# Splitting the last pair's final quarter-product, its squared norm and its residual into column halves, with the partial sum moved to the vector engine

A Trainium2 kernel in raw Bass, reviewed for correctness before it was run.

## The reference

~~~python
import numpy as np
import jax
import jax.numpy as jnp
def _softmax(x, axis=-1):
    return jax.nn.softmax(x, axis=axis)
def _gelu(x):
    return jax.nn.gelu(x, approximate=True)
def _silu(x):
    return jax.nn.silu(x)
def _sigmoid(x):
    return jax.nn.sigmoid(x)
def _layernorm(x, axis=-1, eps=1e-05):
    m = jnp.mean(x, axis=axis, keepdims=True)
    v = jnp.var(x, axis=axis, keepdims=True)
    return (x - m) / jnp.sqrt(v + eps)
def _scatter_add(tgt, idx, src, axis=0):
    return tgt.at[idx].add(src)
def _segment_sum(src, seg, n):
    return jax.ops.segment_sum(src, seg, n)
kernel_name = 'mk_adaln_ffn_d1_seqx_r4_145234'
def setup_inputs(seed: int=0):
    np.random.seed(seed)
    _w = jnp.asarray
    def _rec_inputs():
        import jax
        import jax.numpy as jnp
        _rk = jax.random.key(seed)
        x = -7.109e-05 + 0.9999 * jax.random.normal(jax.random.fold_in(_rk, 1), (128, 64, 1024), jnp.float32)
        _lenS = 64 - jax.random.randint(jax.random.fold_in(_rk, 7), (128,), 0, max(1, 64 // 4) + 1, jnp.int32)
        _lenS2 = 64 - jax.random.randint(jax.random.fold_in(_rk, 8), (128,), 0, max(1, 64 // 4) + 1, jnp.int32)
        itok_B_0_15 = jax.random.randint(jax.random.fold_in(_rk, 11), (128,), 0, 16, jnp.int32)
        return (x, itok_B_0_15)
    x, itok_B_0_15 = _rec_inputs()
    def _L0_cond_setup():
        import jax, jax.numpy as jnp
        import numpy as np
        NUM_CONDITIONS = 16
        IN_CH = 64
        OUT_CH = 64
        B = 64
        T = 1024
        key = jax.random.key(seed)
        k_x, k_w, k_c = jax.random.split(key, 3)
        x = jax.random.normal(k_x, (B, IN_CH, T), dtype=jnp.float32)
        bound = float(np.sqrt(6.0 / IN_CH))
        weights = jax.random.uniform(k_w, (NUM_CONDITIONS, IN_CH, OUT_CH), dtype=jnp.float32, minval=-bound, maxval=bound)
        condition = jax.random.randint(k_c, (B,), 0, NUM_CONDITIONS, dtype=jnp.int64)
        return {'x': x, 'weights': weights, 'condition': condition}
    _L0_cond_all = _L0_cond_setup()
    _L0_cond_in = {k: v for k, v in _L0_cond_all.items() if k in ('weights',)}
    del _L0_cond_all
    def _L0_ffn_setup():
        import jax, jax.numpy as jnp
        import numpy as np
        C_CLAMP = 0.5
        EPS = 1e-06
        key = jax.random.key(seed)
        ks = jax.random.split(key, 6)
        B_, S, D, O, R, E = (4, 512, 1024, 1024, 16, 8)
        x = jax.random.normal(ks[0], (B_, S, D), dtype=jnp.float32)
        W = jax.random.normal(ks[1], (O, D), dtype=jnp.float32) * (1.0 / np.sqrt(D))
        b = jax.random.normal(ks[2], (O,), dtype=jnp.float32) * 0.01
        A = jax.random.normal(ks[3], (E, D, R), dtype=jnp.float32) * (1.0 / np.sqrt(D))
        Bm = jax.random.normal(ks[4], (E, R, O), dtype=jnp.float32) * (1.0 / np.sqrt(R))
        p_scores = jax.random.uniform(ks[5], (E,), dtype=jnp.float32)
        return {'x': x, 'W': W, 'b': b, 'A': A, 'B': Bm, 'p_scores': p_scores}
    _L0_ffn_all = _L0_ffn_setup()
    _L0_ffn_in = {k: v for k, v in _L0_ffn_all.items() if k in ('W', 'b', 'A', 'B', 'p_scores')}
    del _L0_ffn_all
    return {'x': x, 'itok_B_0_15': itok_B_0_15, 'L0_cond_weights': _L0_cond_in['weights'], 'L0_ffn_W': _L0_ffn_in['W'], 'L0_ffn_b': _L0_ffn_in['b'], 'L0_ffn_A': _L0_ffn_in['A'], 'L0_ffn_B': _L0_ffn_in['B'], 'L0_ffn_p_scores': _L0_ffn_in['p_scores']}
def reference(x, itok_B_0_15, L0_cond_weights, L0_ffn_W, L0_ffn_b, L0_ffn_A, L0_ffn_B, L0_ffn_p_scores):
    import jax
    import jax.numpy as jnp
    def _L0_cond_ref(x, weights, condition):
        import jax, jax.numpy as jnp
        import numpy as np
        NUM_CONDITIONS = 16
        IN_CH = 64
        OUT_CH = 64
        B = 64
        T = 1024
        W = weights[condition]
        return jnp.einsum('bct,bcd->bdt', x, W)
    def _L0_ffn_ref(x, W, b, A, B, p_scores):
        import jax, jax.numpy as jnp
        import numpy as np
        C_CLAMP = 0.5
        EPS = 1e-06
        z = jnp.einsum('bsd,od->bso', x, W) + b
        u = jnp.einsum('bsd,edr->ebsr', x, A)
        m = jnp.einsum('ebsr,ero,e->bso', u, B, p_scores)
        norm_z = jnp.linalg.norm(z, axis=-1, keepdims=True)
        norm_m = jnp.linalg.norm(m, axis=-1, keepdims=True)
        gamma = jnp.minimum(C_CLAMP * norm_z / (norm_m + EPS), 1.0)
        return z + gamma * m
    x = x + _L0_ffn_ref(_L0_cond_ref(x, L0_cond_weights, itok_B_0_15), L0_ffn_W, L0_ffn_b, L0_ffn_A, L0_ffn_B, L0_ffn_p_scores)
    return x
_drawn_inputs = setup_inputs
def setup_inputs(seed=0):
    import zlib
    import numpy as np
    out = dict(_drawn_inputs(seed))
    spreads = {}
    factors = {'L0_ffn_b': 8.0}
    for name, (base, spread) in spreads.items():
        noise = np.random.default_rng([zlib.crc32(name.encode()), seed]).standard_normal(out[name].shape)
        drawn = base * np.exp(spread * noise) if base else spread * noise
        out[name] = jnp.asarray(drawn.astype(out[name].dtype))
    for name, factor in factors.items():
        out[name] = (out[name] * factor).astype(out[name].dtype)
    return out
~~~

## The kernel before

This version passed the check below.

Parts that the change does not touch are left out, as marked.

~~~python
import concourse.bass as bass
from concourse import mybir
from contextlib import ExitStack
def conditioned_clamped_low_rank_linear_kernel(
    nc: bass.Bass,
    x: bass.AP,
    condition: bass.AP,
    cond_w: bass.AP,
    w: bass.AP,
    b: bass.AP,
    a: bass.AP,
    bm: bass.AP,
    p_scores: bass.AP,
    out: bass.AP,
):
    fp32 = mybir.dt.float32
    fp32r = mybir.dt.float32r
    bf16 = mybir.dt.bfloat16
    i32 = mybir.dt.int32
    ALU = mybir.AluOpType
    ACT = mybir.ActivationFunctionType
    B, C, D = x.shape
    E = cond_w.shape[1]
    _, X, R = a.shape
    P = 128
    PER = P // C
    TILES = B // PER
    PAIRS = TILES // 2
    KC = D // P
    HC = KC // 2
    H = D // 2
    XR = X * R
    WARM = 8
    STEPS = PAIRS // 2
    CLAMP, EPS = 0.5, 1e-6
    W11, W21, W22, T1, T2, T3, T4 = range(7)
    W12 = T4
    W_ORDER = (W11, W12, W21, W22)
    T_ORDER = (T4, T2, T1, T3)
    S1, S2, S3, S4 = range(4)
    S_ORDER = (S2, S3, S1, S4)
# ... lines 42 to 47 left out
    with ctx:
        def sb(name, shape, dt):
            return ctx.enter_context(nc.sbuf_tensor(name, shape, dt))
        def pb(name, shape):
            return ctx.enter_context(nc.psum_tensor(name, shape, fp32))
        def sem(name):
            return ctx.enter_context(nc.semaphore(name))
        with ExitStack() as loaded:
            w_hi_raw, w_lo_raw = (loaded.enter_context(nc.sbuf_tensor(name, [P, 7, HC, H], fp32))
                                  for name in ("w_hi_raw", "w_lo_raw"))
            a_lo_raw = loaded.enter_context(nc.sbuf_tensor("a_lo_raw", [P, KC, XR], fp32))
            b_lo_raw = loaded.enter_context(nc.sbuf_tensor("b_lo_raw", [P, D], fp32))
            u_raw = loaded.enter_context(nc.sbuf_tensor("u_raw", [P, 2 * P], fp32))
# ... lines 61 to 64 left out
        u_lo = sb("u_lo", [P, 2 * P], fp32r)
        a_hi = sb("a_hi", [P, KC, XR], fp32r)
        b_hi = sb("b_hi", [P, D], fp32r)
        bias = sb("bias", [P, 3, H], fp32)
        mixer = sb("mixer", [P, 2, P], fp32)
        x_in = sb("x_in", [P, 4, D], fp32)
        y = sb("y", [P, KC, 2, 2 * P], fp32r)
        s_hi = sb("s_hi", [P, 4, HC, P], fp32r)
        s_lo = sb("s_lo", [P, 4, HC, P], fp32r)
        s14 = sb("s14", [P, 2, HC, P], fp32)
        s23 = sb("s23", [P, 2, HC, P], fp32)
        u_hi = sb("u_hi", [P, 2 * P], fp32r)
        z0 = sb("z0", [P, 2, D], fp32)
        z1 = sb("z1", [P, D], fp32)
        squares = sb("squares", [P, D], bf16)
        cond_ids = sb("cond_ids", [1, B], i32)
        stats = sb("stats", [P, 24], fp32)
        half = stats[:, 0:1]
        p_col = stats[:, 1:2]
        table_out = stats[:, 2:3]
        z11_sq, z12_sq = stats[:, 3:4], stats[:, 4:5]
        def stat(n, r):
            return stats[:, 6 + 2 * n + r:7 + 2 * n + r]
        Z_SQ, M_SQ, NORM_Z, NORM_M, TWICE_M, HALF_OVER_M, GAMMA = range(7)
        y_hi, y_lo = y[:, :, 0, :], y[:, :, 1, :]
        lo, up_ = slice(0, H), slice(H, D)
        idle = squares[:, lo]
        raw11 = w_hi_raw[:, T1, :, :]
        raw12 = w_lo_raw[:, T1, :, :]
        raw21 = w_hi_raw[:, T3, :, :]
        raw22 = w_lo_raw[:, T2, :, :]
        raw = {W11: raw11, W12: raw12, W21: raw21, W22: raw22}
        raw_t = {T1: raw12, T2: raw22, T3: w_lo_raw[:, T3, :, :], T4: raw21}
        a_raw = a_lo_raw[:, :, :]
        b_raw = b_lo_raw[:, :]
        mix_ps = pb("mix_ps", [P, 2, H])
        a_ps = pb("a_ps", [P, H])
        b_ps = pb("b_ps", [P, H])
        c_ps = pb("c_ps", [P, H])
        m_ps = pb("m_ps", [P, D])
        u_ps = pb("u_ps", [P, H])
        m_last_ps = mix_ps[:, :, :].rearrange("p h n -> p (h n)")
        x_loaded = [sem(f"x_loaded{s}") for s in range(4)]
        mixer_loaded = [sem(f"mixer_loaded{r}") for r in range(2)]
        out0_stored = sem("out0_stored")
        out1_stored = sem("out1_stored")
        w_loaded = {n: [sem(f"w{name}_{k}_loaded") for k in range(HC)]
                    for n, name in ((W11, "11"), (W12, "12"), (W21, "21"), (W22, "22"))}
# ... lines 113 to 154 left out
        z22_ready = sem("z22_ready")
        z11_squared = sem("z11_squared")
        z12_squared = sem("z12_squared")
        z1_squared = sem("z1_squared")
        m_squared = [sem(f"m{r}_squared") for r in range(2)]
        z0_sum_ready = sem("z0_sum_ready")
        norm_z_ready = [sem(f"norm_z{r}_ready") for r in range(2)]
        norm_m_ready = [sem(f"norm_m{r}_ready") for r in range(2)]
        residual0_ready = sem("residual0_ready")
        residual1_ready = sem("residual1_ready")
        u_done = sem("u_done")
        u_copied = sem("u_copied")
        u_summed = sem("u_summed")
        u_hi_ready = sem("u_hi_ready")
        u_lo_ready = sem("u_lo_ready")
        m_done = [sem(f"m{r}_done") for r in range(2)]
        twice_m_ready = [sem(f"twice_m{r}_ready") for r in range(2)]
        over_m_ready = [sem(f"over_m{r}_ready") for r in range(2)]
        gamma_ready = [sem(f"gamma{r}_ready") for r in range(2)]
        out0_ready = sem("out0_ready")
        out1_ready = sem("out1_ready")
        def steps(engine, step):
            step(0, True, False)
            with engine.Fori(1, STEPS - 1) as i:
                step(i, False, False)
            step(STEPS - 1, False, True)
        def halves(t, h):
            return 2 * t + h + 1
        def s_count(p, n):
            return 4 * (p - 1) + S_ORDER.index(n) + 1
        def w_count(n, k):
            return HC * W_ORDER.index(n) + k + 1
        def t_count(n, g):
            return 2 * T_ORDER.index(n) + g + 1
        def chunks(operand, g):
            return operand[:, 2 * g:2 * g + 2, :]
        def y_part(tile, r, h):
            return tile[:, h * HC:(h + 1) * HC, r * P:(r + 1) * P]
        def mixed(h):
            return mix_ps[:, h, :].rearrange("p (k n) -> p k n", k=HC)
        def mixed_1(h):
            return m_ps[:, h * H:(h + 1) * H].rearrange("p (k n) -> p k n", k=HC)
        def first_condition(engine, t, q):
# ... lines 198 to 207 left out
        def _(sp):
# ... lines 209 to 217 left out
            sp.dma_start(cond_ids[:, :], condition.rearrange("(o n) -> o n", o=1)).then_inc(ids_loaded, 16)
            sp.dma_start(x_in[:, 0, :], x_tiles[0]).then_inc(x_loaded[0], 16)
            sp.wait_ge(mixer_zeroed, 1)
            sp.wait_ge(ids_loaded, 16)
            sp.dma_start(first_mixer(0, 0), cond_block(first_condition(sp, 0, 0))).then_inc(mixer_loaded[0], 16)
            sp.dma_start(x_in[:, 1, :], x_tiles[1]).then_inc(x_loaded[1], 16)
            sp.dma_start(first_mixer(1, 0), cond_block(first_condition(sp, 1, 0))).then_inc(mixer_loaded[1], 16)
            load_w(W11, (2, 3))
# ... lines 226 to 234 left out
            for r in range(2):
                sp.dma_start(x_in[:, 2 + r, :], x_tiles[2 + r]).then_inc(x_loaded[2 + r], 16)
            sp.wait_ge(ids_loaded, 16)
            for r in range(2):
                sp.wait_ge(mix_done, halves(r, 1))
                load_mixer(2 + r, r)
            def step(i, first, last):
                for j in range(2):
# ... lines 243 to 246 left out
                    if first:
                        sp.wait_ge(residual0_ready, 2)
                        sp.dma_start(x_in[:, 0, :], x_tiles[4]).then_inc(x_loaded[0], 16)
                        sp.wait_ge(mix_done, halves(2, 1))
                        load_mixer(4, 0)
# ... lines 252 to 259 left out
                    if not first and not closing:
                        sp.wait_ge(residual0_ready, 2 * p)
                        sp.dma_start(x_in[:, 2 * (1 - j), :], x_tiles[2 * p + 2]
                                     ).then_inc(x_loaded[2 * (1 - j)], 16)
                        load_mixer(2 * p + 2, 0)
                    sp.wait_ge(out0_ready, p)
                    sp.dma_start(out_tiles[2 * p - 2], z0[:, 1 - j, :]).then_inc(out0_stored, 16)
            steps(sp, step)
            for h, c in enumerate((lo, up_)):
                sp.wait_ge(out1_ready, PAIRS + h)
                sp.dma_start(out_tiles[TILES - 1][:, c], z1[:, c]).then_inc(out1_stored, 16)
            sp.wait_ge(out0_ready, PAIRS)
            sp.dma_start(out_tiles[TILES - 2][:, lo], z0[:, 1, lo]).then_inc(out0_stored, 16)
            sp.wait_ge(out0_stored, 16 * (PAIRS + 1))
            sp.wait_ge(out1_stored, 16 * (PAIRS + 1))
        @block.gpsimd
        def _(pool):
            def make_s1(p):
                pool.wait_ge(s2_made, p)
                nc.gpsimd.tensor_tensor(s14[:, 0, :, :], s23[:, 0, :, :], s14[:, 0, :, :], ALU.add).then_inc(s1_made, 1)
            def make_s4(p):
                pool.wait_ge(s2_made, p)
                nc.gpsimd.tensor_tensor(s14[:, 1, :, :], s14[:, 1, :, :], s23[:, 0, :, :],
                                        ALU.subtract).then_inc(s4_made, 1)
            def residual1(p, slot):
                pool.wait_ge(z1_squared, p + 1)
                nc.gpsimd.tensor_tensor(z1[:, :], z1[:, :], x_in[:, slot, :], ALU.add).then_inc(residual1_ready, 1)
            def residual0(p, par, h):
                cols = slice(h * H, (h + 1) * H)
                pool.wait_ge(z12_squared if h else z11_squared, p + 1)
                nc.gpsimd.tensor_tensor(z0[:, par, cols], z0[:, par, cols], x_in[:, 2 * par, cols],
                                        ALU.add).then_inc(residual0_ready, 1)
            def norm_z0(p):
                pool.wait_ge(z11_squared, p + 1)
                pool.wait_ge(z12_squared, p + 1)
                nc.gpsimd.tensor_tensor(stat(Z_SQ, 0), z11_sq, z12_sq, ALU.add).then_inc(z0_sum_ready, 1)
                pool.wait_ge(z0_sum_ready, p + 1)
                nc.gpsimd.tensor_tensor(stat(NORM_Z, 0), stat(Z_SQ, 0), half, ALU.pow).then_inc(norm_z_ready[0], 1)
            def norm_z1(p):
                pool.wait_ge(z1_squared, p + 1)
                nc.gpsimd.tensor_tensor(stat(NORM_Z, 1), stat(Z_SQ, 1), half, ALU.pow).then_inc(norm_z_ready[1], 1)
            def norm_m(p, r):
                pool.wait_ge(m_squared[r], p + 1)
                nc.gpsimd.tensor_tensor(stat(NORM_M, r), stat(M_SQ, r), half, ALU.pow).then_inc(norm_m_ready[r], 1)
            nc.gpsimd.memset(squares[:, :], 0.0).then_inc(idle_set, 1)
            nc.gpsimd.memset(half, 0.5).then_inc(half_set, 1)
            pool.wait_ge(half_set, 1)
            def step(i, first, last):
                for j in range(2):
                    p = 2 * i + j
                    opening = first and j == 0
                    if first and j == 1:
                        norm_z1(0)
                        norm_m(0, 1)
                        norm_z0(0)
                    elif not opening:
                        norm_z1(p - 1)
                        residual1(p - 1, 2 * (1 - j) + 1)
                        norm_m(p - 1, 1)
                        make_s1(p)
                        norm_z0(p - 1)
                        residual0(p - 1, 1 - j, 1)
                        make_s4(p)
                    if not opening:
                        residual0(p, j, 0)
                        norm_m(p - 1, 0)
            steps(pool, step)
            norm_m(PAIRS - 1, 1)
            norm_z1(PAIRS - 1)
            norm_m(PAIRS - 1, 0)
            norm_z0(PAIRS - 1)
        @block.scalar
        def _(act):
            def split_w(n, chunks_of_w=range(HC)):
                for k in chunks_of_w:
                    act.wait_ge(w_loaded[n][k], 16)
                    nc.scalar.copy(w_hi[:, n, k, :], raw[n][:, k, :]).then_inc(w_hi_ready, 1)
            def split_t(n, g):
                act.wait_ge({T1: t1_made, T2: t2_made, T3: t3_made, T4: t4_made}[n], g + 1)
                if n == T4:
                    act.wait_ge(plain_done, 4)
                elif n == T1:
                    act.wait_ge(w_lo_ready, w_count(W11, HC - 1))
                elif n == T3:
                    act.wait_ge(t_lo_ready, t_count(T4, g))
                nc.scalar.copy(chunks(w_hi[:, n, :, :], g), chunks(raw_t[n], g)).then_inc(t_hi_ready, 1)
            def split_y(t, r, h, source=mixed):
                act.wait_ge(mix_done, halves(t, h))
                nc.scalar.copy(y_part(y_hi, r, h), source(h)).then_inc(y_hi_ready, 1)
            def copy_y(p, h, first):
                if not first:
                    act.wait_ge(s_lo_ready, s_count(p - 1, S4 if h else S1))
                nc.scalar.copy(s14[:, h, :, :], mixed(h)).then_inc(y_copied, 1)
            def split_s(p, n, first=False):
                act.wait_ge({S1: s1_made, S2: s2_made, S3: s3_made, S4: s4_made}[n], p)
                if not first:
                    act.wait_ge(p_done[{S1: 5, S2: 6, S3: 7, S4: 3}[n]], p - 1)
                nc.scalar.copy(s_hi[:, n, :, :], s_raw(n)).then_inc(s_hi_ready, 1)
            def copy_u(p, first):
                act.wait_ge(u_done, p + 1)
# ... lines 360 to 365 left out
            def square_z11(p, par, opening):
                act.wait_ge(z11_ready, p + 1)
                if not opening:
                    act.wait_ge(z12_squared, p)
                    act.wait_ge(m_squared[1], p)
                    act.wait_ge(z0_sum_ready, p)
                nc.scalar.activation(squares[:, lo], z0[:, par, lo], ACT.Square,
                                     accum_out=z11_sq).then_inc(z11_squared, 1)
            def square_z12(p, par, before):
                act.wait_ge(z12_ready, p + 1)
                act.wait_ge(before, p + 1)
                nc.scalar.activation(squares[:, lo], z0[:, par, up_], ACT.Square,
                                     accum_out=z12_sq).then_inc(z12_squared, 1)
            def square_z1(p, opening):
                act.wait_ge(z21_ready, p + 1)
                act.wait_ge(z22_ready, p + 1)
                if opening:
                    act.wait_ge(z12_squared, 1)
                else:
                    act.wait_ge(m_squared[0], p)
                    act.wait_ge(norm_z_ready[1], p)
                nc.scalar.activation(squares[:, :], z1[:, :], ACT.Square,
                                     accum_out=stat(Z_SQ, 1)).then_inc(z1_squared, 1)
            def square_m1(p, opening):
                act.wait_ge(m_done[1], p + 1)
# ... lines 391 to 393 left out
                nc.scalar.activation(squares[:, :], m_ps[:, :], ACT.Square,
                                     accum_out=stat(M_SQ, 1)).then_inc(m_squared[1], 1)
            def square_m0(p, first):
                act.wait_ge(m_done[0], p + 1)
                act.wait_ge(z11_squared, p + 2)
                if not first:
                    act.wait_ge(norm_m_ready[0], p)
                nc.scalar.activation(squares[:, :], m_ps[:, :], ACT.Square,
                                     accum_out=stat(M_SQ, 0)).then_inc(m_squared[0], 1)
            act.dma_start(raw11[:, 0, :], w_blocks[W11][0]).then_inc(w_loaded[W11][0], 16)
            act.wait_ge(half_set, 1)
            nc.scalar.activation(table_out, half, ACT.Square).then_inc(table_loaded, 1)
            act.wait_ge(mixer_zeroed, 1)
            act.wait_ge(ids_loaded, 16)
# ... lines 408 to 470 left out
                            split_y(2 * p + 3, 1, h)
                    if not closing:
                        square_z1(p, False)
                        square_m1(p, False)
            steps(act, step)
            act.wait_ge(m_done[1], PAIRS)
            act.wait_ge(m_squared[0], PAIRS - 1)
            act.wait_ge(norm_m_ready[1], PAIRS - 1)
            nc.scalar.activation(squares[:, :], m_ps[:, :], ACT.Square,
                                 accum_out=stat(M_SQ, 1)).then_inc(m_squared[1], 1)
            act.wait_ge(z21_ready, PAIRS)
            act.wait_ge(z22_ready, PAIRS)
            act.wait_ge(m_squared[1], PAIRS)
            act.wait_ge(norm_z_ready[1], PAIRS - 1)
            nc.scalar.activation(squares[:, :], z1[:, :], ACT.Square,
                                 accum_out=stat(Z_SQ, 1)).then_inc(z1_squared, 1)
            act.wait_ge(m_done[0], PAIRS)
            act.wait_ge(z1_squared, PAIRS)
            act.wait_ge(norm_m_ready[0], PAIRS - 1)
            nc.scalar.activation(squares[:, :], m_last_ps, ACT.Square,
                                 accum_out=stat(M_SQ, 0)).then_inc(m_squared[0], 1)
            square_z12(PAIRS - 1, 1, m_squared[0])
            act.wait_ge(out0_ready, PAIRS + 1)
            act.dma_start(out_tiles[TILES - 2][:, up_], z0[:, 1, up_]).then_inc(out0_stored, 16)
        @block.vector
        def _(dve):
            def split_w(n, chunks_of_w=range(HC)):
                for k in chunks_of_w:
                    dve.wait_ge(w_hi_ready, w_count(n, k))
                    nc.vector.tensor_tensor(w_lo[:, n, k, :], raw[n][:, k, :], w_hi[:, n, k, :].bitcast(fp32),
                                            ALU.subtract).then_inc(w_lo_ready, 1)
            def make_t3(g):
                nc.vector.tensor_tensor(chunks(raw_t[T3], g), chunks(raw22, g), chunks(raw12, g), ALU.subtract
                                        ).then_inc(t3_made, 1)
            def make_t1(g):
                dve.wait_ge(t3_made, g + 1)
                dve.wait_ge(w_lo_ready, w_count(W12, 2 * g + 1))
                nc.vector.tensor_tensor(chunks(raw_t[T1], g), chunks(raw12, g), chunks(raw11, g), ALU.subtract
                                        ).then_inc(t1_made, 1)
            def make_t2(g):
                dve.wait_ge(t1_made, g + 1)
                dve.wait_ge(w_lo_ready, w_count(W22, 2 * g + 1))
                nc.vector.tensor_tensor(chunks(raw_t[T2], g), chunks(raw22, g), chunks(raw_t[T1], g), ALU.subtract
                                        ).then_inc(t2_made, 1)
# ... lines 515 to 519 left out
            def split_t(n, g):
# ... lines 521 to 525 left out
                nc.vector.tensor_tensor(chunks(w_lo[:, n, :, :], g), chunks(raw_t[n], g),
                                        chunks(w_hi[:, n, :, :], g).bitcast(fp32), ALU.subtract
                                        ).then_inc(t_lo_ready, 1)
            def split_y(p, r, h, opening=False, source=mixed):
                dve.wait_ge(y_hi_ready, halves(2 * p + r, h))
                if r == 0 and not opening:
# ... lines 532 to 549 left out
            def sum_u(p):
                dve.wait_ge(u_copied, p + 1)
                nc.vector.tensor_tensor(u_raw[:, :], u_ps[:, 0:2 * P], u_raw[:, :], ALU.add).then_inc(u_summed, 1)
            def split_u(p):
                dve.wait_ge(u_hi_ready, p + 1)
                nc.vector.tensor_tensor(u_lo[:, :], u_raw[:, :], u_hi[:, :].bitcast(fp32),
                                        ALU.subtract).then_inc(u_lo_ready, 1)
            def make_gamma(p, r):
# ... lines 558 to 560 left out
                dve.wait_ge(twice_m_ready[r], p + 1)
                nc.vector.reciprocal(stat(HALF_OVER_M, r), stat(TWICE_M, r)).then_inc(over_m_ready[r], 1)
                dve.wait_ge(norm_z_ready[r], p + 1)
                dve.wait_ge(over_m_ready[r], p + 1)
                nc.vector.tensor_scalar(stat(GAMMA, r), stat(NORM_Z, r), stat(HALF_OVER_M, r), 1.0, ALU.mult,
                                        ALU.min).then_inc(gamma_ready[r], 1)
            def add_m0(p, par):
                dve.wait_ge(gamma_ready[0], p + 1)
                dve.wait_ge(residual0_ready, 2 * p + 2)
                nc.vector.scalar_tensor_tensor(out=z0[:, par, :], in0=m_ps[:, :], scalar=stat(GAMMA, 0), in1=z0[:, par, :],
                                               op0=ALU.mult, op1=ALU.add).then_inc(out0_ready, 1)
            def add_m1(p):
                dve.wait_ge(gamma_ready[1], p + 1)
                dve.wait_ge(residual1_ready, p + 1)
                nc.vector.scalar_tensor_tensor(out=z1[:, :], in0=m_ps[:, :], scalar=stat(GAMMA, 1), in1=z1[:, :],
                                               op0=ALU.mult, op1=ALU.add).then_inc(out1_ready, 1)
            def make_u2(p, par):
                dve.wait_ge(p_done[6], p)
                dve.wait_ge(p1_biased, p)
                nc.vector.tensor_tensor(z0[:, par, up_], b_ps[:, :], z0[:, par, up_], ALU.add).then_inc(u2_ready, 1)
            def make_u3(p, par):
                dve.wait_ge(p_done[7], p)
                dve.wait_ge(u2_ready, p)
                nc.vector.tensor_tensor(z1[:, up_], b_ps[:, :], z0[:, par, up_], ALU.add).then_inc(u3_ready, 1)
            def make_z11(p, par):
                dve.wait_ge(p_done[2], p)
                nc.vector.tensor_tensor(z0[:, par, lo], b_ps[:, :], bias[:, 0, :], ALU.add).then_inc(z11_ready, 1)
            def make_z12(p, par):
                dve.wait_ge(p_done[3], p)
# ... lines 590 to 615 left out
            dve.wait_ge(plain_done, 5)
            nc.vector.tensor_tensor(z0[:, 0, lo], b_ps[:, :], bias[:, 0, :], ALU.add).then_inc(z11_ready, 1)
            dve.wait_ge(b_hi_ready, 1)
            nc.vector.tensor_tensor(b_lo[:, :], b_raw, b_hi[:, :].bitcast(fp32), ALU.subtract).then_inc(b_lo_ready, 1)
# ... lines 620 to 623 left out
            dve.wait_ge(plain_done, 6)
            nc.vector.tensor_tensor(z1[:, lo], a_ps[:, :], bias[:, 0, :], ALU.add).then_inc(z21_ready, 1)
            make_t2(0)
            sum_u(0)
            make_t2(1)
            split_u(0)
            dve.wait_ge(plain_done, 7)
            nc.vector.tensor_tensor(z0[:, 0, up_], c_ps[:, :], bias[:, 1, :], ALU.add).then_inc(z12_ready, 1)
            make_t4(0)
            for h in range(2):
                split_y(1, 0, h)
            make_t4(1)
            dve.wait_ge(plain_done, 8)
            nc.vector.tensor_tensor(z1[:, up_], m_ps[:, lo], bias[:, 1, :], ALU.add).then_inc(z22_ready, 1)
            dve.wait_ge(z11_squared, 1)
            dve.wait_ge(z12_squared, 1)
            nc.vector.tensor_tensor(z0[:, 0, :], z0[:, 0, :], x_in[:, 0, :], ALU.add).then_inc(residual0_ready, 2)
            split_t(T4, 0)
            split_t(T4, 1)
# ... lines 643 to 648 left out
            dve.wait_ge(z1_squared, 1)
            nc.vector.tensor_tensor(z1[:, :], z1[:, :], x_in[:, 1, :], ALU.add).then_inc(residual1_ready, 1)
            make_gamma(0, 1)
            add_m1(0)
            split_t(T2, 1)
            split_s(1, S2)
            dve.wait_ge(s2_made, 1)
            nc.vector.tensor_tensor(s14[:, 0, :, :], s23[:, 0, :, :], s14[:, 0, :, :], ALU.add).then_inc(s1_made, 1)
            split_t(T1, 0)
            make_z11(1, 1)
# ... lines 659 to 669 left out
            def step(i, first, last):
                for j in range(2):
# ... lines 672 to 686 left out
                        add_p4_bias(p)
                    make_gamma(p - 1, 0)
                    add_m0(p - 1, 1 - j)
                    split_u(p)
                    if not first:
                        make_u2(p, j)
                    if not closing:
                        for h in range(2):
                            split_y(p + 1, 0, h)
                    make_u3(p, j)
                    dve.wait_ge(p4_biased, p)
                    dve.wait_ge(u3_ready, p)
                    nc.vector.tensor_tensor(z1[:, lo], z1[:, lo], z1[:, up_], ALU.add).then_inc(z21_ready, 1)
                    dve.wait_ge(z21_ready, p + 1)
                    make_z22(p)
                    if not closing:
                        split_y(p + 1, 1, 0)
                        make_s3(p + 1, False)
                        split_y(p + 1, 1, 1)
                        make_s2(p + 1, False)
            steps(dve, step)
            dve.wait_ge(z21_ready, PAIRS)
            dve.wait_ge(z22_ready, PAIRS)
            nc.vector.tensor_tensor(x_in[:, 3, :], z1[:, :], x_in[:, 3, :], ALU.add).then_inc(residual1_ready, 1)
            make_gamma(PAIRS - 1, 1)
            def close_1(c):
                nc.vector.scalar_tensor_tensor(out=z1[:, c], in0=m_ps[:, c], scalar=stat(GAMMA, 1), in1=x_in[:, 3, c],
                                               op0=ALU.mult, op1=ALU.add).then_inc(out1_ready, 1)
            dve.wait_ge(z1_squared, PAIRS)
            dve.wait_ge(gamma_ready[1], PAIRS)
            dve.wait_ge(residual1_ready, PAIRS)
            close_1(lo)
            make_z12(PAIRS - 1, 1)
            close_1(up_)
            dve.wait_ge(z12_ready, PAIRS)
            nc.vector.tensor_tensor(x_in[:, 2, up_], z0[:, 1, up_], x_in[:, 2, up_], ALU.add).then_inc(residual0_ready, 1)
            make_gamma(PAIRS - 1, 0)
            dve.wait_ge(gamma_ready[0], PAIRS)
            dve.wait_ge(residual0_ready, 2 * PAIRS)
            for c, x_sum in ((lo, z0[:, 1, lo]), (up_, x_in[:, 2, up_])):
                nc.vector.scalar_tensor_tensor(out=z0[:, 1, c], in0=m_last_ps[:, c], scalar=stat(GAMMA, 0), in1=x_sum,
                                               op0=ALU.mult, op1=ALU.add).then_inc(out0_ready, 1)
        @block.tensor
        def _(pe):
            def mix(r, slot, h, source=mixed):
                for k in range(HC):
                    made = nc.tensor.matmul(source(h)[:, k, :],
                                            x_in[:, slot, (h * HC + k) * P:(h * HC + k + 1) * P],
                                            mixer[:, r, :], start=True, stop=True)
                made.then_inc(mix_done, 1)
            def product(bank, hi, lo_, n, start=True, stop=True, w_arrives=False, group_open=False):
                for k in range(HC):
                    if w_arrives:
                        pe.wait_ge(w_hi_ready, w_count(n, k))
                        pe.wait_ge(w_lo_ready, w_count(n, k))
                    passes = [(hi, w_hi), (hi, w_lo), (lo_, w_hi)]
                    for i, (left, right) in enumerate(passes):
                        summed = nc.tensor.matmul(bank, left[:, k, :], right[:, n, k, :],
                                                  start=(start and k == 0 and i == 0),
                                                  stop=(stop and k == HC - 1 and i == 2),
                                                  skip_group_check=stop and not start and not group_open)
                return summed
            def product_y(bank, r, h, n, start=True):
                return product(bank[:, :], y_part(y_hi, r, h), y_part(y_lo, r, h), n, start)
            def product_s(bank, s, n, start=True):
                return product(bank[:, :], s_hi[:, s, :, :], s_lo[:, s, :, :], n, start)
            def plain(bank, r, h, n):
                product(bank, y_part(y_hi, r, h), y_part(y_lo, r, h), n, h == 0, h == 1, r == 0, True
                        ).then_inc(plain_done, 1)
            def y_ready(t, h):
                pe.wait_ge(y_hi_ready, halves(t, h))
                pe.wait_ge(y_lo_ready, halves(t, h))
            def s_ready(p, n):
                pe.wait_ge(s_hi_ready, s_count(p, n))
                pe.wait_ge(s_lo_ready, s_count(p, n))
            def u_ready(p):
                pe.wait_ge(u_hi_ready, p + 1)
                pe.wait_ge(u_lo_ready, p + 1)
            def down(p):
                def both(k):
                    return nc.tensor.matmul(u_ps[:, :], a_hi[:, k, :], y[:, k, :, :], start=(k == 0), stop=(k == KC - 1))
                both(0)
                for k in range(KC):
                    nc.tensor.matmul(u_ps[:, 0:2 * P], a_lo[:, k, :], y[:, k, 0, :], start=False, stop=False)
                for k in range(1, HC):
                    both(k)
                pe.wait_ge(y_lo_ready, halves(2 * p + 1, 1))
                for k in range(HC, KC):
                    summed = both(k)
                summed.then_inc(u_done, 1)
            def up(r, m):
                part = slice(r * P, (r + 1) * P)
                passes = [(u_hi, b_hi), (u_hi, b_lo), (u_lo, b_hi)]
                for n, (left, right) in enumerate(passes):
                    for h in range(2):
                        c = slice(h * H, (h + 1) * H)
                        summed = nc.tensor.matmul(m[:, c], left[:, part], right[:, c], start=(n == 0), stop=(n == 2))
                summed.then_inc(m_done[r], 1)
            def mix_next_0(i, j, p):
                pe.wait_ge(x_loaded[2 * (1 - j)], 16 * (i + j + 1))
# ... lines 787 to 833 left out
            def step(i, first, last):
                for j in range(2):
# ... lines 836 to 842 left out
                    else:
                        pe.wait_ge(u3_ready, p - 1)
                    product_y(b_ps, 0, 0, W11).then_inc(p_done[1], 1)
                    pe.wait_ge(y_hi_ready, halves(2 * p + 1, 1))
                    pe.wait_ge(y_lo_ready, halves(2 * p + 1, 0))
                    down(p)
                    pe.wait_ge(p1_biased, p)
                    product_y(b_ps, 0, 1, W21, False).then_inc(p_done[2], 1)
                    pe.wait_ge(out1_ready, p)
                    up(0, m_ps)
# ... lines 853 to 856 left out
                    else:
                        pe.wait_ge(p4_biased, p - 1)
                    product_y(a_ps, 1, 1, T4).then_inc(p_done[4], 1)
                    s_ready(p, S2)
                    if first:
                        pe.wait_ge(t_hi_ready, t_count(T2, 1))
                        pe.wait_ge(t_lo_ready, t_count(T2, 1))
                    pe.wait_ge(z11_ready, p + 1)
                    product_s(b_ps, S2, T2).then_inc(p_done[6], 1)
                    if not closing:
                        mix_next_0(i, j, p)
                    s_ready(p, S1)
                    if first:
                        pe.wait_ge(t_hi_ready, t_count(T1, 1))
                        pe.wait_ge(t_lo_ready, t_count(T1, 1))
                    pe.wait_ge(z12_ready, p)
                    product_s(c_ps, S1, T1).then_inc(p_done[5], 1)
                    s_ready(p, S3)
                    if first:
                        pe.wait_ge(t_hi_ready, t_count(T3, 1))
                        pe.wait_ge(t_lo_ready, t_count(T3, 1))
                    pe.wait_ge(u2_ready, p)
                    product_s(b_ps, S3, T3).then_inc(p_done[7], 1)
                    if not closing:
                        mix_next_1(i, j, p)
                    u_ready(p)
                    pe.wait_ge(out0_ready, p)
                    up(1, m_ps)
                    if closing:
                        up(0, m_last_ps)
                    s_ready(p, S4)
                    pe.wait_ge(z22_ready, p + 1)
                    product_s(c_ps, S4, W22, False).then_inc(p_done[3], 1)
            steps(pe, step)
_INS = ['x', 'itok_B_0_15', 'L0_cond_weights', 'L0_ffn_W', 'L0_ffn_b', 'L0_ffn_A', 'L0_ffn_B', 'L0_ffn_p_scores']
def kernel(**inputs):
    import numpy as _np
    import concourse.bacc as _bacc
    from concourse import mybir as _mybir
    from concourse.bass_utils import run_bass_kernel_spmd as _run
    nc = _bacc.Bacc("TRN2", target_bir_lowering=False, num_devices=1)
    arrays, args = {}, []
    laid_out = dict(inputs)
    laid_out['L0_ffn_W'] = _np.transpose(inputs['L0_ffn_W'])
    laid_out['L0_ffn_A'] = _np.transpose(inputs['L0_ffn_A'], (1, 0, 2))
    laid_out['L0_cond_weights'] = _np.transpose(inputs['L0_cond_weights'], (1, 0, 2))
    for name in _INS:
        a = _np.ascontiguousarray(laid_out[name])
        arrays[f"in_{name}_dram"] = a
        args.append(nc.dram_tensor(f"in_{name}_dram", a.shape, _mybir.dt.from_np(a.dtype), kind="ExternalInput").ap())
    shape = inputs['x'].shape
    args.append(nc.dram_tensor("out_0_dram", shape, _mybir.dt.float32, kind="ExternalOutput").ap())
    conditioned_clamped_low_rank_linear_kernel(nc, *args)
    r = _run(nc, [arrays], core_ids=[0])
    return r.results[0]["out_0_dram"]
~~~

## The change

The end of the kernel is a serial chain: the last product P3 finishes, z12 is formed, squared and normed, and only then can the last tile be written. The change cuts that chain into two 256-column halves for the closing pair. P5 is folded into the third quarter of `z0` early, so P3's first half can go into the free bank `a_ps` and be added and squared while PE still accumulates the second half in `c_ps`. The vector engine then combines three partial square sums and adds the residual by halves, and GpSimd keeps only the final square root.

~~~diff
--- before.py
+++ after.py
@@ -82,13 +82,16 @@
         half = stats[:, 0:1]
         p_col = stats[:, 1:2]
         table_out = stats[:, 2:3]
         z11_sq, z12_sq = stats[:, 3:4], stats[:, 4:5]
+        z12_last_sq, z0_part = stats[:, 5:6], stats[:, 20:21]
         def stat(n, r):
             return stats[:, 6 + 2 * n + r:7 + 2 * n + r]
         Z_SQ, M_SQ, NORM_Z, NORM_M, TWICE_M, HALF_OVER_M, GAMMA = range(7)
         y_hi, y_lo = y[:, :, 0, :], y[:, :, 1, :]
         lo, up_ = slice(0, H), slice(H, D)
+        Q = H // 2
+        third, fourth = slice(H, H + Q), slice(H + Q, D)
         idle = squares[:, lo]
         raw11 = w_hi_raw[:, T1, :, :]
         raw12 = w_lo_raw[:, T1, :, :]
         raw21 = w_hi_raw[:, T3, :, :]
@@ -172,8 +175,10 @@
         over_m_ready = [sem(f"over_m{r}_ready") for r in range(2)]
         gamma_ready = [sem(f"gamma{r}_ready") for r in range(2)]
         out0_ready = sem("out0_ready")
         out1_ready = sem("out1_ready")
+        z0_part_ready = sem("z0_part_ready")
+        z12_p5_added = sem("z12_p5_added")
         def steps(engine, step):
             step(0, True, False)
             with engine.Fori(1, STEPS - 1) as i:
                 step(i, False, False)
@@ -326,9 +331,10 @@
             steps(pool, step)
             norm_m(PAIRS - 1, 1)
             norm_z1(PAIRS - 1)
             norm_m(PAIRS - 1, 0)
-            norm_z0(PAIRS - 1)
+            pool.wait_ge(z0_sum_ready, PAIRS)
+            nc.gpsimd.tensor_tensor(stat(NORM_Z, 0), stat(Z_SQ, 0), half, ALU.pow).then_inc(norm_z_ready[0], 1)
         @block.scalar
         def _(act):
             def split_w(n, chunks_of_w=range(HC)):
                 for k in chunks_of_w:
@@ -488,9 +494,15 @@
             act.wait_ge(z1_squared, PAIRS)
             act.wait_ge(norm_m_ready[0], PAIRS - 1)
             nc.scalar.activation(squares[:, :], m_last_ps, ACT.Square,
                                  accum_out=stat(M_SQ, 0)).then_inc(m_squared[0], 1)
-            square_z12(PAIRS - 1, 1, m_squared[0])
+            act.wait_ge(m_squared[0], PAIRS)
+            act.wait_ge(z0_sum_ready, PAIRS - 1)
+            act.wait_ge(z12_ready, PAIRS)
+            nc.scalar.activation(squares[:, 0:Q], z0[:, 1, third], ACT.Square, accum_out=z12_sq).then_inc(z12_squared, 1)
+            act.wait_ge(z12_ready, PAIRS + 1)
+            nc.scalar.activation(squares[:, Q:H], z0[:, 1, fourth], ACT.Square,
+                                 accum_out=z12_last_sq).then_inc(z12_squared, 1)
             act.wait_ge(out0_ready, PAIRS + 1)
             act.dma_start(out_tiles[TILES - 2][:, up_], z0[:, 1, up_]).then_inc(out0_stored, 16)
         @block.vector
         def _(dve):
@@ -704,8 +716,10 @@
                         make_s3(p + 1, False)
                         split_y(p + 1, 1, 1)
                         make_s2(p + 1, False)
             steps(dve, step)
+            dve.wait_ge(p_done[5], PAIRS - 1)
+            nc.vector.tensor_tensor(z0[:, 1, third], c_ps[:, 0:Q], z0[:, 1, third], ALU.add).then_inc(z12_p5_added, 1)
             dve.wait_ge(z21_ready, PAIRS)
             dve.wait_ge(z22_ready, PAIRS)
             nc.vector.tensor_tensor(x_in[:, 3, :], z1[:, :], x_in[:, 3, :], ALU.add).then_inc(residual1_ready, 1)
             make_gamma(PAIRS - 1, 1)
@@ -715,15 +729,25 @@
             dve.wait_ge(z1_squared, PAIRS)
             dve.wait_ge(gamma_ready[1], PAIRS)
             dve.wait_ge(residual1_ready, PAIRS)
             close_1(lo)
-            make_z12(PAIRS - 1, 1)
+            dve.wait_ge(z12_p5_added, 1)
+            for n, (c, p3) in enumerate(((third, a_ps[:, 0:Q]), (fourth, c_ps[:, Q:H]))):
+                dve.wait_ge(p_done[3], PAIRS - 1 + n)
+                nc.vector.tensor_tensor(z0[:, 1, c], p3, z0[:, 1, c], ALU.add).then_inc(z12_ready, 1)
+            dve.wait_ge(z11_squared, PAIRS)
+            dve.wait_ge(z12_squared, PAIRS)
+            nc.vector.tensor_tensor(z0_part, z11_sq, z12_sq, ALU.add).then_inc(z0_part_ready, 1)
+            for n, c in enumerate((third, fourth)):
+                dve.wait_ge(z12_ready, PAIRS + n)
+                nc.vector.tensor_tensor(x_in[:, 2, c], z0[:, 1, c], x_in[:, 2, c], ALU.add).then_inc(residual0_ready, 1)
+            dve.wait_ge(z0_part_ready, 1)
+            dve.wait_ge(z12_squared, PAIRS + 1)
+            nc.vector.tensor_tensor(stat(Z_SQ, 0), z0_part, z12_last_sq, ALU.add).then_inc(z0_sum_ready, 1)
             close_1(up_)
-            dve.wait_ge(z12_ready, PAIRS)
-            nc.vector.tensor_tensor(x_in[:, 2, up_], z0[:, 1, up_], x_in[:, 2, up_], ALU.add).then_inc(residual0_ready, 1)
             make_gamma(PAIRS - 1, 0)
             dve.wait_ge(gamma_ready[0], PAIRS)
-            dve.wait_ge(residual0_ready, 2 * PAIRS)
+            dve.wait_ge(residual0_ready, 2 * PAIRS + 1)
             for c, x_sum in ((lo, z0[:, 1, lo]), (up_, x_in[:, 2, up_])):
                 nc.vector.scalar_tensor_tensor(out=z0[:, 1, c], in0=m_last_ps[:, c], scalar=stat(GAMMA, 0), in1=x_sum,
                                                op0=ALU.mult, op1=ALU.add).then_inc(out0_ready, 1)
         @block.tensor
@@ -733,24 +757,24 @@
                     made = nc.tensor.matmul(source(h)[:, k, :],
                                             x_in[:, slot, (h * HC + k) * P:(h * HC + k + 1) * P],
                                             mixer[:, r, :], start=True, stop=True)
                 made.then_inc(mix_done, 1)
-            def product(bank, hi, lo_, n, start=True, stop=True, w_arrives=False, group_open=False):
+            def product(bank, hi, lo_, n, start=True, stop=True, w_arrives=False, group_open=False, c=slice(0, H)):
                 for k in range(HC):
                     if w_arrives:
                         pe.wait_ge(w_hi_ready, w_count(n, k))
                         pe.wait_ge(w_lo_ready, w_count(n, k))
                     passes = [(hi, w_hi), (hi, w_lo), (lo_, w_hi)]
                     for i, (left, right) in enumerate(passes):
-                        summed = nc.tensor.matmul(bank, left[:, k, :], right[:, n, k, :],
+                        summed = nc.tensor.matmul(bank, left[:, k, :], right[:, n, k, c],
                                                   start=(start and k == 0 and i == 0),
                                                   stop=(stop and k == HC - 1 and i == 2),
                                                   skip_group_check=stop and not start and not group_open)
                 return summed
             def product_y(bank, r, h, n, start=True):
                 return product(bank[:, :], y_part(y_hi, r, h), y_part(y_lo, r, h), n, start)
-            def product_s(bank, s, n, start=True):
-                return product(bank[:, :], s_hi[:, s, :, :], s_lo[:, s, :, :], n, start)
+            def product_s(bank, s, n, start=True, c=slice(0, H)):
+                return product(bank[:, c], s_hi[:, s, :, :], s_lo[:, s, :, :], n, start, c=c)
             def plain(bank, r, h, n):
                 product(bank, y_part(y_hi, r, h), y_part(y_lo, r, h), n, h == 0, h == 1, r == 0, True
                         ).then_inc(plain_done, 1)
             def y_ready(t, h):
@@ -885,9 +909,15 @@
                     if closing:
                         up(0, m_last_ps)
                     s_ready(p, S4)
                     pe.wait_ge(z22_ready, p + 1)
-                    product_s(c_ps, S4, W22, False).then_inc(p_done[3], 1)
+                    if closing:
+                        pe.wait_ge(p4_biased, p)
+                        product_s(a_ps, S4, W22, True, slice(0, Q)).then_inc(p_done[3], 1)
+                        pe.wait_ge(z12_p5_added, 1)
+                        product_s(c_ps, S4, W22, False, slice(Q, H)).then_inc(p_done[3], 1)
+                    else:
+                        product_s(c_ps, S4, W22, False).then_inc(p_done[3], 1)
             steps(pe, step)
 _INS = ['x', 'itok_B_0_15', 'L0_cond_weights', 'L0_ffn_W', 'L0_ffn_b', 'L0_ffn_A', 'L0_ffn_B', 'L0_ffn_p_scores']
 def kernel(**inputs):
     import numpy as _np
~~~

## The check

The check is the build for the chip, then a run in the instruction-level simulator with its race detector on. The run must end, and the outputs must be finite and agree with the reference within bounds. The ways it can end:

A. it passes
B. a data race: two accesses to the same memory (SBUF, PSUM or DRAM) that nothing orders, a PSUM bank conflict among them
C. a semaphore race: a wait that different increments can meet, or an increment or clear that is not ordered with a wait and can change what the wait sees
D. deadlock or hang: instructions wait on each other for ever, whether the build finds the cycle, the simulator stops, or the run times out
E. NaN or inf turns up in an output or on the way
F. wrong values: finite, but they differ from the reference by more than the check allows
G. a read of memory that was never written or still holds another tile's data, or an access out of bounds
H. the build refuses the kernel: no space, an operand or instruction that the hardware rules do not allow, or a check of the builder such as low-precision accumulation
I. the chip stops the program with an error

## The review, before the run

Sizes: B=128, C=64 and D=1024 give PAIRS=32, H=512, Q=256. The closing pair is p=31.

**PSUM `c_ps` (least trusted place).** It holds P5 of pair 31.
- DVE reads `c_ps[:, 0:Q]` after `p_done[5]` ≥ 31 and signals `z12_p5_added`.
- PE accumulates P3 into `c_ps[:, Q:H]` only after `pe.wait_ge(z12_p5_added, 1)`. It has also waited for `z22_ready` ≥ 32, which covers the whole-bank read that forms z22.
- DVE next reads the bank after `p_done[3]` ≥ 32. PE and DVE never overlap in this bank.
- The accumulation has start=False. P5's writes left the has_written bits set on all 512 columns, so columns Q:H add. The only new start=True is in another bank. `skip_group_check` evaluates to True, as in the old full-width call.

**PSUM `a_ps`.** Its last content is P4 of pair 31. PE waits `p4_biased` ≥ 31, the same release the loop uses one pair later. The start..stop group covers `a_ps[:, 0:Q]` and is read after `p_done[3]` ≥ 31. PE is then writing `c_ps`, a different bank.

**`p_done[3]` count.** Pairs 1..30 give 30 and the two closing halves give 31 and 32. The DVE waits are `PAIRS - 1 + n`, so 31 and 32. Each wait names the right half.

**`z12_ready`.** It is 31 before the tail, then 32 and 33. ACT and DVE wait for 32 and 33. PE's in-loop wait is at most 31.

**`z12_squared`.** It reaches 33, from ACT alone. DVE waits 32 before `z0_part` and 33 before the final sum.

**`z0_sum_ready`.** GpSimd runs norm_z0 for pairs 0..30, giving 31. DVE adds the 32nd. That increment follows `z12_squared` ≥ 33, and ACT's squares follow `act.wait_ge(z0_sum_ready, PAIRS - 1)`. The two incrementing engines are therefore ordered.

**`residual0_ready`.** The opening DVE op gives 2, GpSimd gives 61 (63 in all), and the two tail halves reach 65. The final wait is `2 * PAIRS + 1` = 65, the full total, so no subset can meet it. The other waits, at most 62, are met before DVE leaves its loop.

**Stats columns.** stat() covers columns 6..19. Columns 5 and 20 are free among the visible names, and `stats` has 24. `z12_sq` is rewritten after GpSimd's last read (`z0_sum_ready` ≥ 31). DVE overwrites `Z_SQ` after it has seen `norm_z_ready[0]` ≥ 31 in make_gamma(30, 0). GpSimd overwrites `NORM_Z` after DVE's read for gamma 30, through `gamma_ready[0]` and then `z0_sum_ready`.

**`z0` and `x_in`.**
- make_u3 orders DVE after u2, and the P5 add follows `u3_ready`.
- The second add to `third` waits `z12_p5_added`, and each residual half waits its own `z12_ready`.
- The last write of `z0[:, 1, up_]` follows both ACT squares and both residual reads.
- `x_in[:, 2, lo]` is read by GpSimd; DVE writes only the upper columns.

**`squares`.** The two quarters are disjoint, and both follow `m_squared[0]` ≥ 32.

**Deadlock.** PE needs `z12_p5_added`, the first DVE op after the loop, whose input exists before z22. ACT needs `z12_ready`. DVE needs `z1_squared` and the norms for gamma 1, which ACT and GpSimd produce before they wait on the new chain. GpSimd serves `norm_m(PAIRS - 1, 0)` before it blocks on `z0_sum_ready`. `close_1(up_)` moves later, and SP merely waits longer. There is no cycle.

**Operands.** `right[:, n, k, c]` and `bank[:, c]` use the same slice, and W22 columns 0:Q map to output columns 512..767. Moving width 256 in fp32r already occurs in down(). Each DVE op has at most one PSUM input.

**Numerics.** (U2+P5)+P3 replaces U2+(P5+P3). The norm is the same sum in three parts, and `accum_out` overwrites, as the loop relies on.

What remains doubtful is only hidden code: the body of add_p4_bias and any unseen user of column 5 or 20.

A 88%, B 4%, C 2%, D 2%, E 0.5%, F 2%, G 0.5%, H 1%, I 0%.

Forecast: A.

## The result

The version passed the check. It also gave the right result on a Trainium2 chip.

## An earlier try

An earlier version of this change failed with a data race:

~~~text
PsumBankConflict: PSUM bank conflict (core 0): DVE READ(c_ps) and the earlier PE WRITE(c_ps) both use PSUM bank 4, partitions 0-31, and nothing orders them: the earlier instruction is PE instruction #4128 and engine DVE is only synchronized with PE instructions through #4116. Two engines may not access one 2048-byte PSUM bank within the same 32-partition quadrant at the same time, reads included and whether or not their bytes overlap (here partitions 0-127 on PE and 0-127 on DVE): the bank is one single-ported RAM per partition and the hardware does not arbitrate. On trn2 the NEFF runs to completion and NRT reports TRAINIUM_NC_ERROR_TYPE_PSUM_COLLISION (NRT_EXEC_COMPLETED_WITH_ERR, code 1004), a colliding read can return corrupted data and a colliding Activation or DVE write is mostly dropped; measured for every pairing of a PE write, an Activation read or write and a DVE read or write in one block, clean across quadrants and across banks. Order the two with a semaphore wait, or put them on different banks. (neuron-cc's scheduler fences such pairs, in a pass concourse does not run; Tile serializes the accesses to each PSUM bank.)
[cut]
~~~

From that version to this one:

~~~diff
--- before.py
+++ after.py
@@ -171,19 +171,19 @@
         u_hi_ready = sem("u_hi_ready")
         u_lo_ready = sem("u_lo_ready")
         m_done = [sem(f"m{r}_done") for r in range(2)]
         twice_m_ready = [sem(f"twice_m{r}_ready") for r in range(2)]
         over_m_ready = [sem(f"over_m{r}_ready") for r in range(2)]
         gamma_ready = [sem(f"gamma{r}_ready") for r in range(2)]
         out0_ready = sem("out0_ready")
         out1_ready = sem("out1_ready")
         z0_part_ready = sem("z0_part_ready")
-        scaled_ready = sem("scaled_ready")
+        z12_p5_added = sem("z12_p5_added")
         def steps(engine, step):
             step(0, True, False)
             with engine.Fori(1, STEPS - 1) as i:
                 step(i, False, False)
             step(STEPS - 1, False, True)
         def halves(t, h):
             return 2 * t + h + 1
         def s_count(p, n):
             return 4 * (p - 1) + S_ORDER.index(n) + 1
@@ -328,21 +328,18 @@
                     if not opening:
                         residual0(p, j, 0)
                         norm_m(p - 1, 0)
             steps(pool, step)
             norm_m(PAIRS - 1, 1)
             norm_z1(PAIRS - 1)
             norm_m(PAIRS - 1, 0)
             pool.wait_ge(z0_sum_ready, PAIRS)
             nc.gpsimd.tensor_tensor(stat(NORM_Z, 0), stat(Z_SQ, 0), half, ALU.pow).then_inc(norm_z_ready[0], 1)
-            pool.wait_ge(scaled_ready, 1)
-            pool.wait_ge(residual0_ready, 2 * PAIRS + 1)
-            nc.gpsimd.tensor_tensor(z0[:, 1, fourth], z0[:, 1, fourth], x_in[:, 2, fourth], ALU.add).then_inc(out0_ready, 1)
         @block.scalar
         def _(act):
             def split_w(n, chunks_of_w=range(HC)):
                 for k in chunks_of_w:
                     act.wait_ge(w_loaded[n][k], 16)
                     nc.scalar.copy(w_hi[:, n, k, :], raw[n][:, k, :]).then_inc(w_hi_ready, 1)
             def split_t(n, g):
                 act.wait_ge({T1: t1_made, T2: t2_made, T3: t3_made, T4: t4_made}[n], g + 1)
                 if n == T4:
@@ -499,22 +496,19 @@
             nc.scalar.activation(squares[:, :], m_last_ps, ACT.Square,
                                  accum_out=stat(M_SQ, 0)).then_inc(m_squared[0], 1)
             act.wait_ge(m_squared[0], PAIRS)
             act.wait_ge(z0_sum_ready, PAIRS - 1)
             act.wait_ge(z12_ready, PAIRS)
             nc.scalar.activation(squares[:, 0:Q], z0[:, 1, third], ACT.Square, accum_out=z12_sq).then_inc(z12_squared, 1)
             act.wait_ge(z12_ready, PAIRS + 1)
             nc.scalar.activation(squares[:, Q:H], z0[:, 1, fourth], ACT.Square,
                                  accum_out=z12_last_sq).then_inc(z12_squared, 1)
-            act.wait_ge(gamma_ready[0], PAIRS)
-            nc.scalar.activation(z0[:, 1, fourth], m_last_ps[:, fourth], ACT.Copy, scale=stat(GAMMA, 0)
-                                 ).then_inc(scaled_ready, 1)
-            act.wait_ge(out0_ready, PAIRS + 2)
+            act.wait_ge(out0_ready, PAIRS + 1)
             act.dma_start(out_tiles[TILES - 2][:, up_], z0[:, 1, up_]).then_inc(out0_stored, 16)
         @block.vector
         def _(dve):
             def split_w(n, chunks_of_w=range(HC)):
                 for k in chunks_of_w:
                     dve.wait_ge(w_hi_ready, w_count(n, k))
                     nc.vector.tensor_tensor(w_lo[:, n, k, :], raw[n][:, k, :], w_hi[:, n, k, :].bitcast(fp32),
                                             ALU.subtract).then_inc(w_lo_ready, 1)
             def make_t3(g):
@@ -717,46 +711,49 @@
                     nc.vector.tensor_tensor(z1[:, lo], z1[:, lo], z1[:, up_], ALU.add).then_inc(z21_ready, 1)
                     dve.wait_ge(z21_ready, p + 1)
                     make_z22(p)
                     if not closing:
                         split_y(p + 1, 1, 0)
                         make_s3(p + 1, False)
                         split_y(p + 1, 1, 1)
                         make_s2(p + 1, False)
             steps(dve, step)
+            dve.wait_ge(p_done[5], PAIRS - 1)
+            nc.vector.tensor_tensor(z0[:, 1, third], c_ps[:, 0:Q], z0[:, 1, third], ALU.add).then_inc(z12_p5_added, 1)
             dve.wait_ge(z21_ready, PAIRS)
             dve.wait_ge(z22_ready, PAIRS)
             nc.vector.tensor_tensor(x_in[:, 3, :], z1[:, :], x_in[:, 3, :], ALU.add).then_inc(residual1_ready, 1)
             make_gamma(PAIRS - 1, 1)
             def close_1(c):
                 nc.vector.scalar_tensor_tensor(out=z1[:, c], in0=m_ps[:, c], scalar=stat(GAMMA, 1), in1=x_in[:, 3, c],
                                                op0=ALU.mult, op1=ALU.add).then_inc(out1_ready, 1)
             dve.wait_ge(z1_squared, PAIRS)
             dve.wait_ge(gamma_ready[1], PAIRS)
             dve.wait_ge(residual1_ready, PAIRS)
             close_1(lo)
-            for n, (c, p3_c) in enumerate(((third, slice(0, Q)), (fourth, slice(Q, H)))):
+            dve.wait_ge(z12_p5_added, 1)
+            for n, (c, p3) in enumerate(((third, a_ps[:, 0:Q]), (fourth, c_ps[:, Q:H]))):
                 dve.wait_ge(p_done[3], PAIRS - 1 + n)
-                nc.vector.tensor_tensor(z0[:, 1, c], c_ps[:, p3_c], z0[:, 1, c], ALU.add).then_inc(z12_ready, 1)
+                nc.vector.tensor_tensor(z0[:, 1, c], p3, z0[:, 1, c], ALU.add).then_inc(z12_ready, 1)
             dve.wait_ge(z11_squared, PAIRS)
             dve.wait_ge(z12_squared, PAIRS)
             nc.vector.tensor_tensor(z0_part, z11_sq, z12_sq, ALU.add).then_inc(z0_part_ready, 1)
             for n, c in enumerate((third, fourth)):
                 dve.wait_ge(z12_ready, PAIRS + n)
                 nc.vector.tensor_tensor(x_in[:, 2, c], z0[:, 1, c], x_in[:, 2, c], ALU.add).then_inc(residual0_ready, 1)
             dve.wait_ge(z0_part_ready, 1)
             dve.wait_ge(z12_squared, PAIRS + 1)
             nc.vector.tensor_tensor(stat(Z_SQ, 0), z0_part, z12_last_sq, ALU.add).then_inc(z0_sum_ready, 1)
             close_1(up_)
             make_gamma(PAIRS - 1, 0)
             dve.wait_ge(gamma_ready[0], PAIRS)
             dve.wait_ge(residual0_ready, 2 * PAIRS + 1)
-            for c, x_sum in ((lo, z0[:, 1, lo]), (third, x_in[:, 2, third])):
+            for c, x_sum in ((lo, z0[:, 1, lo]), (up_, x_in[:, 2, up_])):
                 nc.vector.scalar_tensor_tensor(out=z0[:, 1, c], in0=m_last_ps[:, c], scalar=stat(GAMMA, 0), in1=x_sum,
                                                op0=ALU.mult, op1=ALU.add).then_inc(out0_ready, 1)
         @block.tensor
         def _(pe):
             def mix(r, slot, h, source=mixed):
                 for k in range(HC):
                     made = nc.tensor.matmul(source(h)[:, k, :],
                                             x_in[:, slot, (h * HC + k) * P:(h * HC + k + 1) * P],
                                             mixer[:, r, :], start=True, stop=True)
@@ -908,20 +905,22 @@
                         mix_next_1(i, j, p)
                     u_ready(p)
                     pe.wait_ge(out0_ready, p)
                     up(1, m_ps)
                     if closing:
                         up(0, m_last_ps)
                     s_ready(p, S4)
                     pe.wait_ge(z22_ready, p + 1)
                     if closing:
-                        for c in (slice(0, Q), slice(Q, H)):
-                            product_s(c_ps, S4, W22, False, c).then_inc(p_done[3], 1)
+                        pe.wait_ge(p4_biased, p)
+                        product_s(a_ps, S4, W22, True, slice(0, Q)).then_inc(p_done[3], 1)
+                        pe.wait_ge(z12_p5_added, 1)
+                        product_s(c_ps, S4, W22, False, slice(Q, H)).then_inc(p_done[3], 1)
                     else:
                         product_s(c_ps, S4, W22, False).then_inc(p_done[3], 1)
             steps(pe, step)
 _INS = ['x', 'itok_B_0_15', 'L0_cond_weights', 'L0_ffn_W', 'L0_ffn_b', 'L0_ffn_A', 'L0_ffn_B', 'L0_ffn_p_scores']
 def kernel(**inputs):
     import numpy as _np
     import concourse.bacc as _bacc
     from concourse import mybir as _mybir
     from concourse.bass_utils import run_bass_kernel_spmd as _run
~~~

## Which parts matter

Each of these was run through the same check:

- the change without its part at lines 330 to 492 (from `norm_z0(PAIRS - 1)`) of the kernel before: failed with a data race ("RaceCondition: Single-core race (core 0) / READ(z0) without proper synchronization with prior op WRITE(z0) which is DVE instruction #925, but this READ is only synchronized with DVE instructions through #924. / Prior Instruction I-1683 : DVE TensorTensor wait:S[p3_done]>=32 out=[dt.float32@z0_set+1792:[[2048, 128], [1, 256]]] in=[dt.float32@c_ps_set+256:[[512, 128], [1, 256]], dt.float32@z0_set+1792:[[2048, 128], [1, 256]]] op=AluOpType.add  update:S[z12_ready]++1")
- the change without its part at lines 708 to 725 (from `dve.wait_ge(z21_ready, PAIRS)`) of the kernel before: deadlocked ("DeadlockException: Deadlock detected! / simulate(): machine quiescent with 32 timeline(s) still parked — deadlock: /   core 0 I-1116: parked on DeviceAcquire { device: Engine { engine: Activation, component: WAIT_STAGE }, role: OTHER, parts: DeviceParts { mask: 65535, mode: 0 } }")
- the change without its part at lines 751 to 889 (from `def product_s(bank, s, n, start=True):`) of the kernel before: failed with a data race ("PsumBankConflict: PSUM bank conflict (core 0): PE WRITE(c_ps) and the earlier DVE READ(c_ps) both use PSUM bank 4, partitions 0-31, and nothing orders them: the earlier instruction is DVE instruction #918 and engine PE is only synchronized with DVE instructions through #917. Two engines may not access one 2048-byte PSUM bank within the same 32-partition quadrant at the same time, reads included and whether or not their bytes overlap (here partitions 0-127 on DVE and 0-127 on PE): the bank is one single-ported RAM per partition and the hardware does not a")

## Why

**Bank `c_ps`.** The risk is that PE works on one half of a PSUM bank while DVE works on the other half.

The earlier try did this. Both halves of P3 went to `c_ps`, and DVE read the first half after its own `p_done[3]` increment. The tool reported DVE's read against PE #4128, with DVE synchronized only through #4116. The gap is 12, which is the length of one half: HC = 4 chunks times three passes. Disjoint columns did not help, because the rule goes by bank and 32-partition quadrant.

The present version removes the overlap in two steps:
- The first half goes to another bank: `product_s(a_ps, S4, W22, True, slice(0, Q))`.
- P5's left half (`c_ps[:, 0:Q]`) is read out of `c_ps` beforehand, and PE waits for that with `pe.wait_ge(z12_p5_added, 1)`.

DVE returns to `c_ps` only at `p_done[3]` = 32, after PE's last product.

The run without the PE part shows that DVE's early read of `c_ps` must be ordered before PE. PE then wrote all of `c_ps` with no wait on `z12_p5_added`, and the tool named DVE read #918, with PE synchronized only through #917. The run without the GpSimd and ACT part names the `fourth` add as DVE #925, with the same DVE code. Counting back gives the `third` add, `close_1(lo)`, three instructions of `make_gamma` (one of them assumed in left-out lines), the x add, and then the P5 add at 918.

**Accumulation flags.** `a_ps` still holds P4, so the first half needs start=True. The second half needs start=False, to add onto P5 in columns Q:H. The other choice would give wrong sums by the Trainium skill's page "PSUM — Partial Sum Buffer" (not run).

**`z12_ready`.** It is 31 before the tail, then 32 and 33. ACT squares `third` at `PAIRS` and `fourth` at `PAIRS + 1`. With the GpSimd and ACT part left out, the old `square_z12` waits for 32 and reads all of `up_`. The tool reported a read of `z0` synchronized only through #924, while #925 writes `z0_set+1792`. That offset is 1024 + 768, the start of `fourth`.

**The producers on DVE.** With the DVE part left out, the run deadlocked with an Activation instruction parked. ACT comes to `act.wait_ge(z12_ready, PAIRS + 1)`, but the old DVE tail calls `make_z12` once, so the count stops at 32. PE stands at `z12_p5_added`, and GpSimd at `z0_sum_ready` ≥ 32. With this part gone, nothing increments either of them far enough. The printed message does not say which ACT wait was parked.

**`residual0_ready`.** It gets 2 from the opening, 61 from GpSimd and 2 from the tail, so 65, and the wait is `2 * PAIRS + 1`. A wait of 64 would be met by the first tail half alone (not run).

**`z0_sum_ready`.** GpSimd makes 31 increments and DVE makes the 32nd, after `z12_squared` ≥ 33. ACT had waited for 31 before those squares, so the two engines' increments are ordered.

**Not settled.** The wait on `p4_biased` may be redundant. DVE waits for the same count before z21, and PE's wait on `z22_ready` comes after that; removing it was not run. The GpSimd and ACT edits were left out only together. The earlier try's ACT scaling and GpSimd add also went away, and no run shows whether they were sound.

## On a chip

The result states that this version was right on a Trainium2 chip, so what stays open is repetition: how many runs were made is not shown. The skill's PSUM page says that a bank collision is not arbitrated and that wrong accumulation flags raise no error, so on the chip both rest on the order and flags written in the code.

## The review in hindsight

The forecast of A was right. The step that decided it was the treatment of `c_ps` as one bank and not as two column ranges: the review placed DVE's early read before `pe.wait_ge(z12_p5_added, 1)` and DVE's second read after `p_done[3]` ≥ 32. The earlier try failed for want of exactly this separation. The counts also hold: 32 and 33 for `z12_ready`, 65 for `residual0_ready`, 32 for `z0_sum_ready`.

There is one small flaw. The review says that the wait on `z22_ready` "covers the whole-bank read that forms z22" as if it were visible, but the body of `make_z22` is left out, and the closing list of hidden code does not name it. The run without the PE part agrees with the claim: PE was synchronized through DVE #917, the instruction just before the P5 add.

## What to carry to other kernels

When a product is split into column halves so that a reader can start early, check banks and not columns alone: a reader of the finished half still conflicts with an unordered matmul writing the other half of the same bank. If one half moves to another bank, check that every earlier read of either bank is ordered by a semaphore before the next write to it, and that the accumulation flags suit what each bank holds. When one increment becomes two, recount every wait on that semaphore: an old wait left at the old number can be met by the first half alone, and a wait raised without its second increment can hang.
